# A change to a kernel

A Trainium2 kernel in raw Bass. Each change is traced through the code before it is run; then its result is given, and at the end why.

## The inputs

From the reference program:

~~~python
kernel_name = 'mk_prb_d1_jaxref_r4_1e84d6'
_drawn_inputs = setup_inputs
def setup_inputs(seed: int=0):
    np.random.seed(seed)
    _w = jnp.asarray
    def _L0_attn_setup():
        import jax, jax.numpy as jnp
        import numpy as np
        N_HEADS = 16
        HEAD_DIM = 64
        ROPE_THETA = 10000.0
        EPS = 1e-06
        def _rmsnorm(x, w):
            rms = jnp.sqrt(jnp.mean(jnp.square(x), axis=-1, keepdims=True) + EPS)
            return x / rms * w
        def _rope(x, cos, sin):
            x1, x2 = jnp.split(x, 2, axis=-1)
            return jnp.concatenate([x1 * cos - x2 * sin, x1 * sin + x2 * cos], axis=-1)
        key = jax.random.key(seed)
        ks = jax.random.split(key, 3)
        B, T, C = (2, 512, 256)
        x = jax.random.normal(ks[0], (B, T, C), dtype=jnp.float32)
        wqkv = jax.random.normal(ks[1], (3 * N_HEADS * HEAD_DIM, C), dtype=jnp.float32) * C ** (-0.5)
        wo = jax.random.normal(ks[2], (C, N_HEADS * HEAD_DIM), dtype=jnp.float32) * (N_HEADS * HEAD_DIM) ** (-0.5)
        q_norm_w = jnp.ones((HEAD_DIM,), dtype=jnp.float32)
        k_norm_w = jnp.ones((HEAD_DIM,), dtype=jnp.float32)
        return {'x': x, 'wqkv': wqkv, 'wo': wo, 'q_norm_w': q_norm_w, 'k_norm_w': k_norm_w}
    _L0_attn_in = _L0_attn_setup()
    def _L0_ffn_setup():
        import jax, jax.numpy as jnp
        import numpy as np
        B, S, H, E = (2, 2048, 256, 8)
        SCALE = 0.5
        key = jax.random.key(seed)
        k1, k2 = jax.random.split(key)
        x = jax.random.normal(k1, (B, S, H), dtype=jnp.float32)
        gate_w = jax.random.normal(k2, (E, H), dtype=jnp.float32) * 0.02
        coeff = SCALE * (1.0 + 0.05 * jnp.arange(E, dtype=jnp.float32))
        expert_w = coeff[:, None, None] * jnp.eye(H, dtype=jnp.float32)
        return {'x': x, 'gate_w': gate_w, 'expert_w': expert_w}
    _L0_ffn_in = _L0_ffn_setup()
    _d = {'L0_attn_x': _L0_attn_in['x'], 'L0_attn_wqkv': _L0_attn_in['wqkv'], 'L0_attn_wo': _L0_attn_in['wo'], 'L0_attn_q_norm_w': _L0_attn_in['q_norm_w'], 'L0_attn_k_norm_w': _L0_attn_in['k_norm_w'], 'L0_ffn_gate_w': _L0_ffn_in['gate_w'], 'L0_ffn_expert_w': _L0_ffn_in['expert_w']}
    _x0 = _d['L0_attn_x']
    _d['L0_attn_x'] = jax.random.normal(jax.random.fold_in(jax.random.key(seed), 1), (16, 512, 256), dtype=_x0.dtype)
    del _x0
    return _d
def setup_inputs(seed=0):
    import zlib
    import numpy as np
    out = dict(_drawn_inputs(seed))
    spreads = {'L0_attn_q_norm_w': (1.0, 0.6), 'L0_attn_k_norm_w': (1.0, 0.6)}
    factors = {}
    for name, (base, spread) in spreads.items():
        noise = np.random.default_rng([zlib.crc32(name.encode()), seed]).standard_normal(out[name].shape)
        drawn = base * np.exp(spread * noise) if base else spread * noise
        out[name] = jnp.asarray(drawn.astype(out[name].dtype))
    for name, factor in factors.items():
        out[name] = (out[name] * factor).astype(out[name].dtype)
    return out
~~~

## The kernel

This version passes the check below. Parts that the changes do not touch are left out, as marked.

~~~python
from contextlib import ExitStack
from functools import lru_cache
import numpy as np
import concourse.bass as bass
from concourse import mybir
from concourse.alu_op_type import AluOpType as ALU
ACT = mybir.ActivationFunctionType
AX = mybir.AxisListType
F32 = mybir.dt.float32
F32R = mybir.dt.float32r
BF16 = mybir.dt.bfloat16
U32 = mybir.dt.uint32
I32 = mybir.dt.int32
P = 128
HEADS = 16
D = 64
HEADS_OF_PAIR = 2
PAIRS = HEADS // HEADS_OF_PAIR
SCALE = D ** -0.5
RMS_EPS = 1e-6
LN_EPS = 1e-5
MASKED = -1e30
TERMS = ((0, 0), (0, 1), (1, 0))
ITEMS = (1, 3, 2, 0)
BANKS = 4
GROUP = 2
DEPTH = 3
LAST = (1, 1, 1, 2, 2, 2, 3, 3, 3, 4, 4, 4, 5, 5, 5)
STATS_PAIR = 4
NORM_PAIR = 5
XT_PAIR = 6
START_PAIR = 1
CHOOSE_PAIR = 7
class Seen:
    def __init__(self, eng):
        self.eng, self.n = eng, {}
    def __call__(self, sem, by=1):
        self.n[sem] = self.n.get(sem, 0) + by
        return self.n[sem]
def block_program(nc, x, wqkv_t, wo_t, norm_w, rope_cos, rope_sin, expert_t, out):
    B, T, C = x.shape
    NT = T // P
    NC = C // P
    E = expert_t.shape[2]
    PW = 2 * D
    U = B * PAIRS
    G = B // GROUP
    GT = GROUP * NT
    NS = GT + E - 1
    assert PW == P and E == PAIRS and C == 2 * P and T == 512 and B % GROUP == 0 and GROUP == 2
    x_rows = x.rearrange("b (t p) c -> b p t c", p=P)
    out_rows = out.rearrange("b (t p) c -> b p t c", p=P)
    with ExitStack() as ctx:
        def sb(name, shape, dt=F32):
            return ctx.enter_context(nc.sbuf_tensor(name, shape, dt))
        def sem(name):
            return ctx.enter_context(nc.semaphore(name))
        w_qkv = sb("w_qkv", [P, 2, NC, E + PAIRS * 3 * PW], F32R)
        w_out = sb("w_out", [P, 2, PAIRS, C], F32R)
        t_cos = sb("t_cos", [P, NT, 2, D])
        t_sin = sb("t_sin", [P, NT, 2, D])
        nw = sb("nw", [P, 2, D])
        ident = sb("ident", [P, P])
        ident_b = sb("ident_b", [P, P], BF16)
        mask_b = sb("mask_b", [P, P], BF16)
        counts_i = sb("counts_i", [P, NS], I32)
        tile_no = sb("tile_no", [P, NS])
        thresholds = sb("thresholds", [P, GT])
        tri_b = sb("tri_b", [P, P], BF16)
        ones_b = sb("ones_b", [P, P], BF16)
        before = sb("before", [P, E, E])
        neg_half = sb("neg_half", [P, 2, 4])
        xin = sb("xin", [P, NT, C])
        xn = sb("xn", [P, GROUP, NT, C])
        acc = sb("acc", [P, 4, NT, C])
        xn_t = sb("xn_t", [P, 2, NC, T], F32R)
        ln_stat = sb("ln_stat", [P, NT, 6])
        ln_mv = sb("ln_mv", [P, NT, 2])
        ln_ve = sb("ln_ve", [P, NT])
        ln_rstd = sb("ln_rstd", [P, NT])
        top = sb("top", [P, NT, 8])
        top_i = sb("top_i", [P, NT, 8], U32)
        chosen = sb("chosen", [P, NT])
        onehot = sb("onehot", [P, GT, E])
        onehot_b = sb("onehot_b", [P, (GT + 1) * E], BF16)
        rank = sb("rank", [P, GT + 1, E])
        filled = sb("filled", [P, E, GT])
        tiles_of_e = sb("tiles_of_e", [P, E])
        earlier = sb("earlier", [P, E, E])
        first_tile = sb("first_tile", [P, E])
        end_tile = sb("end_tile", [P, E])
        passed = sb("passed", [P, NS, E])
        tile_expert = sb("tile_expert", [P, NS])
        tile_expert_i = sb("tile_expert_i", [P, 2, NS], I32)
        slot_of_e = sb("slot_of_e", [P, GT, E])
        slot = sb("slot", [P, GT])
        slot_i = sb("slot_i", [P, 2, GT], U32)
        w_tile = sb("w_tile", [P, DEPTH, 2, NC, C], F32R)
        x_rows_s = sb("x_rows_s", [P, DEPTH, C])
        x_cols_s = sb("x_cols_s", [P, DEPTH, 2, NC, P], F32R)
        y_rows_s = sb("y_rows_s", [P, 2, C])
        y_back = sb("y_back", [P, NT, C])
        scores_g = sb("scores_g", [P, NT, E])
        qk_cos = sb("qk_cos", [P, 2, 2 * PW])
        qk_sin = sb("qk_sin", [P, 2, 2 * PW])
        qk_rot = sb("qk_rot", [P, NT, 2 * PW])
        qk_sq = sb("qk_sq", [P, 2, 4, D + 1])
        ss = sb("ss", [P, NT, 4])
        rms_inv = sb("rms_inv", [P, NT, 4])
        v = sb("v", [P, 3, NT, PW])
        q_t = sb("q_t", [P, 2, T], F32R)
        k_t = sb("k_t", [P, 2, T], F32R)
        prob = sb("prob", [P, 2, sum(range(1, NT + 1)) * P])
        prob_t = sb("prob_t", [P, 2, NT, T])
        neg_max = sb("neg_max", [P, NT, 2])
        row_sum = sb("row_sum", [P, 2, NT, 2])
        sum_inv = sb("sum_inv", [P, NT, 2])
        o_t = sb("o_t", [P, 2, 4, T], F32R)
        w_dram = nc.dram_tensor("w_dram", [E, P, 2, NC, C], F32).ap()
        x_dram = [nc.dram_tensor(f"x_dram{n}", [NS * P, C], F32).ap() for n in range(2)]
        y_dram = [nc.dram_tensor(f"y_dram{n}", [NS * P, C], F32).ap() for n in range(2)]
        ps_s = [ctx.enter_context(nc.psum_tensor(f"ps_s{i}", [P, 2, 512], F32)) for i in range(2)]
        ps_g = [ctx.enter_context(nc.psum_tensor(f"ps_g{i}", [P, 512], F32)) for i in range(BANKS)]
        s_consts_pool = sem("s_consts_pool")
        s_tables = sem("s_tables")
        s_x_first = sem("s_x_first")
        s_w_hi = sem("s_w_hi")
        s_iota_dve = sem("s_iota_dve")
        s_pool_self = sem("s_pool_self")
        s_dve_self = sem("s_dve_self")
        s_masks_pe = sem("s_masks_pe")
        w_loaded = [sem(f"w_loaded{i}") for i in range(6)]
        s_w_free = sem("s_w_free")
        s_x_loaded = sem("s_x_loaded")
        s_x_free = sem("s_x_free")
        s_var_pool = sem("s_var_pool")
        s_rstd_dve = sem("s_rstd_dve")
        s_xn_pe = sem("s_xn_pe")
        s_xt = sem("s_xt")
        s_xt_hi = sem("s_xt_hi")
        s_xt_lo = sem("s_xt_lo")
        s_gate = sem("s_gate")
        s_qkv = sem("s_qkv")
        s_sums = sem("s_sums")
        s_v = sem("s_v")
        s_products = sem("s_products")
        s_rot = sem("s_rot")
        s_scaled = sem("s_scaled")
        s_qk_t = sem("s_qk_t")
        s_qk_hi = sem("s_qk_hi")
        s_qk_lo = sem("s_qk_lo")
        s_scores = sem("s_scores")
        s_max = sem("s_max")
        s_prob = sem("s_prob")
        s_pt = sem("s_pt")
        s_prob_t = sem("s_prob_t")
# ... lines 157 to 192 left out
        def live(u):
            return 0 <= u < U
        def pair_of(u):
            return u % PAIRS
        def batch_of(u):
            return u // PAIRS
        def gate_cols(u):
            return E if pair_of(u) == 0 else 0
        def tile(t):
            return slice(t * P, (t + 1) * P)
        def width(k):
            return (ITEMS[k] + 1) * P
        def turns_x(u):
            return pair_of(u) == XT_PAIR and 0 <= batch_of(u) and batch_of(u) + 1 < B
        def ranks_in(u):
            return batch_of(u) // GROUP if live(u) and u % (GROUP * PAIRS) == PAIRS - 1 else None
        def slots_in(u):
            return ranks_in(u - 1)
        @lru_cache(None)
        def sorted_tiles(u):
            found = []
            for g in range(G):
                for s in range(NS):
                    if u == (U - 6 + LAST[s] if g == G - 1 else min(U - 6, g * GROUP * PAIRS + 13 + s)):
                        found.append(g * NS + s)
            return tuple(found)
        def back_in(u):
            for b in range(B):
                g, half = divmod(b, GROUP)
                if u == (U + half if g == G - 1 else g * GROUP * PAIRS + 28 + 3 * half):
                    return b
            return None
        def added_in(u):
            for b in range(B):
                g, half = divmod(b, GROUP)
                if u == (U + 1 + half if g == G - 1 else min(U, g * GROUP * PAIRS + 30 + 3 * half)):
                    return b
            return None
        def projection(u):
            if not 3 <= u < U + 3:
                return None
            return divmod(u - 3, 2)
        def prob_at(k):
            return sum(width(n) for n in range(k))
        def narrow(k):
            return ITEMS[k] <= 1
        def pt_parts(k):
            return ((0, 2),) if narrow(k) else ((0, 1), (1, 2))
        def pt_count(u, k, part):
            return sum(len(pt_parts(n)) for n in range(NT)) * u + sum(len(pt_parts(n)) for n in range(k)) + part + 1
# ... lines 243 to 273 left out
        def uses_until(u):
            return NC if u < -1 else uses_until(u - 1) + len(uses(u - 1))
        def g_bank(u, use):
            return (uses_until(u) + uses(u).index(use)) % BANKS
        def qkv_bank(u, t):
            return g_bank(u - 1 if t >= 3 else u - 2, f"qkv{t}")
        def qk_bank(u, n):
            return g_bank(u - 1, ("kt", "qt")[n])
        def xt_bank(b, c):
            return g_bank((b - 1) * PAIRS + XT_PAIR, f"xt{c}") if b else c
        def row_parts(b):
            return (slice(0, 2), slice(2, NT)) if b == B - 1 else (slice(0, NT),)
        def scatters(u):
            for n in range(3):
                g = slots_in(u - 1 - n)
                if g is not None and g < G - 1:
                    return g, range(3 * n, min(3 * n + 3, GT))
            for n in range(2):
                g = slots_in(u - n)
                if g == G - 1:
                    return g, range(NT * n, NT * n + NT)
            return None
        def gathers(u):
            found = []
            for n in range(2):
                b = back_in(u - n)
                if b is not None and b < B - GROUP:
                    found.append((b, range(2 * n, 2 * n + 2)))
                elif b is not None and n == 0:
                    found.append((b, range(NT)))
            return found
        def gathered(b):
            return xn[:, b % GROUP, :, :] if b >= B - GROUP else y_back[:, :, :]
        def back_sem(b):
            return (s_y_last[b % GROUP], 16 * NT) if b >= B - GROUP else (s_y_back[b % 2], NT * loads(b))
        def loads(i, of=2):
            return 16 * (i // of + 1)
        staged = (prob_t[:, :, :, :].rearrange("p a t n -> p (a t n)"), prob[:, :, :].rearrange("p h n -> p (h n)"),
                  acc[:, 0:2, :, :].rearrange("p a t c -> p (a t c)"))
        def weight_chunks():
            stop = (0, E + 3 * PW, E + PAIRS * 3 * PW // 2, E + PAIRS * 3 * PW)
            places = ((0, 0), (0, stop[1]), (0, 2 * stop[1]), (0, stop[1] + stop[2]), (1, 0), (2, 0))
            for n, (to, at) in enumerate(places):
                c, first, last = n % NC, stop[n // NC], stop[n // NC + 1]
                yield w_qkv[:, :, c, first:last], wqkv_t[:, c, first:last], staged[to][:, at:at + last - first]
        wo_raw = acc[:, 2:4, :, :].rearrange("p a t (n c) -> p (a t n) c", c=C)
        we_raw = y_back[:, :, :].rearrange("p (n k) c -> p n k c", n=2)
        @block.sync
        def _(sp):
            sp.dma_start(xin[:, :, :], x_rows[0]).then_inc(s_x_first, 16)
            for n, (dst, src, raw) in enumerate(weight_chunks()):
                if n == 2:
                    for dst, table in ((nw[:, :, :], norm_w), (t_cos[:, :, 0, :], rope_cos), (t_sin[:, :, 0, :], rope_sin)):
                        sp.dma_start(dst, table).then_inc(s_consts_pool, 16)
                sp.dma_start(raw, src).then_inc(w_loaded[n], 16)
            sp.dma_start(wo_raw, wo_t).then_inc(s_wo_loaded, 16)
            sp.wait_ge(s_x_zero, 1)
            for n in range(2):
                sp.dma_start(x_dram[n].rearrange("(s p) c -> p s c", p=P),
                             xn[:, 1, 0:1, :].to_broadcast([P, NS, C])).then_inc(s_zeroed, 16)
            for e in range(2):
                sp.dma_start(we_raw[:, e, :, :], expert_t[:, :, e, :]).then_inc(s_we_loaded[e], 16)
            def fetch(i):
                g, s = divmod(i, NS)
                if i >= DEPTH:
                    sp.wait_ge(s_xs_t, i - DEPTH + 1)
                    sp.wait_ge(s_expert, i - DEPTH + 1)
                sp.wait_ge(s_scattered, 16 * GT * (g + 1))
                sp.dma_start(x_rows_s[:, i % DEPTH, :], x_dram[g % 2][s * P:(s + 1) * P, :])\
                    .then_inc(s_xs_loaded[i % DEPTH], 16)
                sp.wait_ge(s_tiles, g + 1)
                for n in range(2):
                    sp.wait_ge(s_we_stored[n], 16 * E // 2)
                e = sp.value_load(tile_expert_i[0:1, g % 2, s:s + 1], min_val=0, max_val=E - 1)
                sp.dma_start(w_tile[:, i % DEPTH, :, :, :].rearrange("p a c n -> p (a c n)").bitcast(F32),
                             w_dram[bass.ds(e, 1), :, :, :, :].rearrange("e p a c n -> p (e a c n)"))\
                    .then_inc(s_w_tile[i % DEPTH], 16)
            def store(i):
                g, s = divmod(i, NS)
                sp.wait_ge(s_ys, i + 1)
                sp.dma_start(y_dram[g % 2][s * P:(s + 1) * P, :], y_rows_s[:, i % 2, :]).then_inc(s_y_stored[i % 2], 16)
            def unit(u):
                if 0 <= u < E:
                    sp.wait_ge(s_we_split, u + 1)
                    sp.dma_start(w_dram[u], w_tile[:, u % 2, :, :, :].bitcast(F32)).then_inc(s_we_stored[u % 2], 16)
                    if u + 2 < E:
                        sp.dma_start(we_raw[:, u % 2, :, :], expert_t[:, :, u + 2, :]).then_inc(s_we_loaded[u % 2], 16)
                b = batch_of(u)
                if live(u) and pair_of(u) == START_PAIR and b + 1 < B:
                    sp.wait_ge(s_x_free, b + 1)
                    sp.dma_start(xin[:, :, :], x_rows[b + 1]).then_inc(s_x_loaded, 16)
                if u == E + 2:
                    for i in range(DEPTH):
                        fetch(i)
                for i in sorted_tiles(u):
                    store(i)
                    if i + DEPTH < G * NS:
                        fetch(i + DEPTH)
                b = added_in(u)
                if b is not None:
                    for n, rows in enumerate(row_parts(b)):
                        sp.wait_ge(s_y_added, b + 1 + n)
                        sp.dma_start(out_rows[b][:, rows, :], acc[:, b % 4, rows, :]).then_inc(s_out_stored[b % 2], 16)
            for u in units:
                unit(u)
            for n in range(2):
                sp.wait_ge(s_out_stored[n], 16 * (B // 2 + n))
        @block.gpsimd
        def _(pool):
            seen = Seen(pool)
            pool.memset(ident[:, :], 0.0)
            pool.memset(ident_b[:, :], 0.0)
            pool.memset(mask_b[:, :], 0.0)
            pool.memset(tri_b[:, :], 0.0)
            pool.memset(ones_b[:, :], 1.0)
            pool.memset(before[:, :, :], 0.0)
            pool.memset(onehot_b[:, GT * E:], 0.0)
            pool.memset(xn[:, 1, 0, :], 0.0).then_inc(s_x_zero, 1)
            pool.memset(neg_half[:, :, :], -0.5)
            pool.memset(qk_sq[:, :, :, D:D + 1], D * RMS_EPS)
            pool.iota(counts_i[:, :], [[1, NS]], base=0, channel_multiplier=0).then_inc(s_pool_self, 1)
            pool.wait_ge(s_pool_self, seen(s_pool_self))
            for m in (ident, ident_b):
                pool.affine_select(out=m[:, :], in_=m[:, :], compare_op=ALU.not_equal, fill=1.0,
                                   base=0, pattern=[[-1, P]], channel_multiplier=1)
            pool.affine_select(out=mask_b[:, :], in_=mask_b[:, :], compare_op=ALU.is_ge, fill=MASKED,
                               base=0, pattern=[[-1, P]], channel_multiplier=1)
            pool.affine_select(out=tri_b[:, :], in_=tri_b[:, :], compare_op=ALU.is_ge, fill=1.0,
                               base=0, pattern=[[-1, P]], channel_multiplier=1).then_inc(s_masks_pe, 1)
            pool.affine_select(out=before[:, :, :], in_=before[:, :, :], compare_op=ALU.is_ge, fill=1.0,
                               base=0, pattern=[[-1, E], [1, E]], channel_multiplier=0)
            pool.tensor_copy(tile_no[:, :], counts_i[:, :]).then_inc(s_iota_dve, 1)
            def row_deviations(b):
                pool.wait_ge(s_var_pool, b + 1)
                pool.tensor_tensor(ln_rstd[:, :], ln_ve[:, :], neg_half[:, 0, :], ALU.pow).then_inc(s_rstd_dve, 1)
            def rotate(u, t):
                cos, sin, rot = [y.rearrange("p (h two d) -> p h two d", two=2, d=D // 2)
                                 for y in (qk_cos[:, t % 2, :], qk_sin[:, t % 2, :], qk_rot[:, t, :])]
                pool.wait_ge(s_products, NT * u + t + 1)
                for a in range(2):
                    r = pool.tensor_tensor(rot[:, :, a, :], cos[:, :, a, :], sin[:, :, 1 - a, :], ALU.add)
                r.then_inc(s_rot, 1)
            def scale(u, ts):
                pool.wait_ge(s_sums, NT * u + ts[-1] + 1)
                pool.tensor_tensor(rms_inv[:, ts[0]:ts[-1] + 1, :], ss[:, ts[0]:ts[-1] + 1, :], neg_half[:, :, :],
                                   ALU.pow).then_inc(s_pool_self, 1)
                pool.wait_ge(s_pool_self, seen(s_pool_self))
                for t in ts:
                    rot = qk_rot[:, t, :].rearrange("p (n d) -> p n d", d=D)
                    r = pool.tensor_tensor(rot, rot, rms_inv[:, t, :].unsqueeze(2).to_broadcast([P, 4, D]), ALU.mult)
                return r
            def scatter_rows(g, ts):
                pool.wait_ge(s_slots, g + 1)
                if g == 0 and ts.start == 0:
                    pool.wait_ge(s_zeroed, 32)
                for t in ts:
                    pool.indirect_dma_start(x_dram[g % 2], bass.IndirectOffsetOnAxis(ap=slot_i[:, g % 2, t:t + 1], axis=0),
                                            xn[:, t // NT, t % NT, :], None).then_inc(s_scattered, 16)
            def gather_rows(b, ts):
                g, half = divmod(b, GROUP)
                for n in range(2):
                    pool.wait_ge(s_y_stored[n], 16 * ((NS * (g + 1) + 1 - n) // 2))
                if 1 <= b < B - GROUP:
                    pool.wait_ge(s_y_added, b)
                for t in ts:
                    at = slot_i[:, g % 2, half * NT + t:half * NT + t + 1]
                    pool.indirect_dma_start(gathered(b)[:, t, :], None, y_dram[g % 2],
                                            bass.IndirectOffsetOnAxis(ap=at, axis=0)).then_inc(back_sem(b)[0], 16)
            def unit(u):
                if live(u + 1):
                    if u >= 0:
                        pool.wait_ge(s_qk_t, 2 * (u + 1))
                    rotate(u + 1, 0)
                    rotate(u + 1, 1)
                    scale(u + 1, (0, 1))
                    rotate(u + 1, 2)
                    rotate(u + 1, 3)
                    scale(u + 1, (2, 3)).then_inc(s_scaled, 1)
                if live(u) and pair_of(u) == STATS_PAIR and batch_of(u) + 1 < B:
                    row_deviations(batch_of(u) + 1)
                if scatters(u):
                    scatter_rows(*scatters(u))
                for b, ts in gathers(u):
                    gather_rows(b, ts)
            row_deviations(0)
            pool.wait_ge(s_consts_pool, 48)
            pool.tensor_scalar(nw[:, 0, :], nw[:, 0, :], SCALE * D, None, ALU.mult)
            for table in (t_cos, t_sin):
                r = pool.tensor_copy(table[:, :, 1, :], table[:, :, 0, :])
            r.then_inc(s_pool_self, 1)
            pool.wait_ge(s_pool_self, seen(s_pool_self))
            for table in (t_cos, t_sin):
                for t in range(NT):
                    r = pool.tensor_tensor(table[:, t, :, :], table[:, t, :, :], nw[:, :, :], ALU.mult)
            r.then_inc(s_tables, 1)
            for u in units:
                unit(u)
        @block.scalar
        def _(act):
            def take_xt(b):
                for c in range(NC):
                    act.wait_ge(s_xt, NC * b + c + 1)
                    act.activation(xn_t[:, 0, c, :], ps_g[xt_bank(b, c)][:, :], ACT.Copy).then_inc(s_xt_hi, 1)
            def take_qkv(u, t):
                gate = gate_cols(u)
                ps = ps_g[qkv_bank(u, t)][:, gate:]
                n = NT * u + t
                act.wait_ge(s_qkv, n + 1)
                if n >= 2:
                    act.wait_ge(s_sums, n - 1)
                act.activation(qk_sq[:, t % 2, :, 0:D], ps[:, 0:2 * PW].rearrange("p (n d) -> p n d", d=D), ACT.Square)
                if gate:
                    act.activation(scores_g[:, t, :], ps_g[qkv_bank(u, t)][:, 0:E], ACT.Copy).then_inc(s_gate, 1)
                act.activation(v[:, u % 3, t, :], ps[:, 2 * PW:3 * PW], ACT.Copy).then_inc(s_v, 1)
            def take_qk(u):
                for n, dst in enumerate((k_t, q_t)):
                    act.wait_ge(s_qk_t, 2 * u + n + 1)
                    act.activation(dst[:, 0, :], ps_g[qk_bank(u, n)][:, :], ACT.Copy).then_inc(s_qk_hi, 1)
            def softmax(u, k):
                i, w, n = ITEMS[k], width(k), NT * u + k
                act.wait_ge(s_max, n + 1)
                if n == 0:
                    act.wait_ge(s_w_free, 6)
                for h in range(HEADS_OF_PAIR):
                    r = act.activation(prob[:, h, prob_at(k):prob_at(k) + w], ps_s[n % 2][:, h, 0:w], ACT.Exp, bias=neg_max[:, i, h:h + 1],
                                       scale=1.0, accum_out=row_sum[:, u % 2, k, h:h + 1])
                    r.then_inc(s_prob, 1)
            def take_pt(u, k):
                i, w = ITEMS[k], width(k)
                if u == 0 and k == 0:
                    act.wait_ge(s_w_free, 4)
                for part, (h0, h1) in enumerate(pt_parts(k)):
                    act.wait_ge(s_pt, pt_count(u, k, part))
                    act.activation(prob_t[:, h0:h1, 0:i + 1, tile(i)],
                                   ps_g[g_bank(u + k // 2, f"pt{k}.{part}")][:, 0:(h1 - h0) * w].rearrange("p (h j q) -> p h j q",
                                                                                                 h=h1 - h0, q=P),
                                   ACT.Copy).then_inc(s_prob_t, 1)
            def scale_probs(u, k):
                n, w = NT * u + k, width(k)
                act.wait_ge(s_inv, 2 * u + k // 2 + 1)
                for h in range(HEADS_OF_PAIR):
                    r = act.activation(prob[:, h, prob_at(k):prob_at(k) + w], prob[:, h, prob_at(k):prob_at(k) + w], ACT.Copy, scale=sum_inv[:, k, h:h + 1])
                r.then_inc(s_narrow, 1)
            def split_weights(n):
                act.wait_ge(s_wo_loaded, 16)
                act.activation(w_out[:, 0, n, :], wo_raw[:, n, :], ACT.Copy)
                act.wait_ge(s_we_loaded[n % 2], loads(n))
                if n >= 2:
                    act.wait_ge(s_we_stored[n % 2], loads(n - 2))
                act.activation(w_tile[:, n % 2, 0, :, :], we_raw[:, n % 2, :, :], ACT.Copy).then_inc(s_split_hi, 1)
            def take_o(u):
                act.wait_ge(s_o, u + 1)
                act.activation(o_t[:, 0, u % 4, :], ps_g[g_bank(u + 1, "o")][:, :], ACT.Copy).then_inc(s_o_hi, 1)
            def take_xs(u, i):
                act.wait_ge(s_xs_t, i + 1)
                act.activation(x_cols_s[:, i % DEPTH, 0, :, :].rearrange("p c t -> p (c t)"), ps_g[g_bank(u, f"xs{i}")][:, 0:C],
                               ACT.Copy).then_inc(s_xs_hi, 1)
            def take_ys(u, i):
                act.wait_ge(s_expert, i + 1)
                if i >= 2:
                    act.wait_ge(s_y_stored[i % 2], loads(i - 2))
                act.activation(y_rows_s[:, i % 2, :], ps_g[g_bank(u, f"ex{i}")][:, 0:C], ACT.Copy).then_inc(s_ys, 1)
# ... lines 536 to 573 left out
                    take_qkv(u + 2, 1)
                if live(u):
                    softmax(u, 3)
                if live(u + 2):
                    take_qkv(u + 2, 2)
                if live(u):
                    scale_probs(u, 3)
                    take_pt(u, 1)
            def high_weights(n):
                dst, src, raw = tuple(weight_chunks())[n]
                act.wait_ge(w_loaded[n], 16)
                act.activation(dst[:, 0, :], raw, ACT.Copy).then_inc(s_w_hi, 1)
            high_weights(0)
            high_weights(1)
            take_xt(0)
            for u in units:
                unit(u)
        @block.tensor
        def _(pe):
            until = [() for _ in range(BANKS)]
            def bank(i, *released):
                for sem, n in until[i]:
                    pe.wait_ge(sem, n)
                until[i] = released
                return ps_g[i]
            def product(ps, lhs, rhs, parts):
                for c in parts:
                    for a, b in TERMS:
                        r = pe.matmul(ps, lhs(a, c), rhs(b, c), start=(c == parts[0] and (a, b) == TERMS[0]),
                                      stop=(c == parts[-1] and (a, b) == TERMS[-1]))
                return r
            def transpose_xn(b):
                pe.wait_ge(s_xn_pe, b + 1)
                for c in range(NC):
                    ps = bank(xt_bank(b, c), (s_xt_lo, NC * b + c + 1))
                    for t in range(NT):
                        r = pe.transpose(ps[:, tile(t)], xn[:, b % GROUP, t, tile(c)], ident[:, :])
                    r.then_inc(s_xt, 1)
            def qkv(u, t):
                b, gate = batch_of(u), gate_cols(u)
                at = E - gate + pair_of(u) * 3 * PW
                if pair_of(u) == 0 and t == 0:
                    pe.wait_ge(s_xt_lo, NC * (b + 1))
                if u in (1, PAIRS // 2) and t == 0:
                    pe.wait_ge(s_w_free, 4 if u == 1 else 6)
                n = NT * u + t
                product(bank(qkv_bank(u, t), (s_products, n + 1))[:, 0:gate + 3 * PW], lambda a, c: xn_t[:, a, c, tile(t)],
                        lambda w, c: w_qkv[:, w, c, at:at + gate + 3 * PW], range(NC)).then_inc(s_qkv, 1)
            def transpose_xs(u, i):
                pe.wait_ge(s_xs_loaded[i % DEPTH], loads(i, DEPTH))
                ps = bank(g_bank(u, f"xs{i}"), (s_xs_lo, i + 1))
                for c in range(NC):
                    r = pe.transpose(ps[:, tile(c)], x_rows_s[:, i % DEPTH, tile(c)], ident[:, :])
                r.then_inc(s_xs_t, 1)
            def expert(u, i):
                pe.wait_ge(s_xs_lo, i + 1)
                pe.wait_ge(s_w_tile[i % DEPTH], loads(i, DEPTH))
                product(bank(g_bank(u, f"ex{i}"), (s_ys, i + 1))[:, 0:C], lambda a, c: x_cols_s[:, i % DEPTH, a, c, :],
                        lambda w, c: w_tile[:, i % DEPTH, w, c, :], range(NC)).then_inc(s_expert, 1)
            def ranks(u):
                g, n = ranks_in(u), (GT + 1) * E
                pe.wait_ge(s_onehot, GROUP * (g + 1))
                ps = bank(g_bank(u, "rank"), (s_rank_taken, g + 1))
                pe.matmul(ps[:, 0:n], tri_b[:, :], onehot_b[:, :], start=True, stop=False, skip_group_check=True)
                for back in range(1, GT + 1):
                    r = pe.matmul(ps[:, back * E:n], ones_b[:, :], onehot_b[:, 0:n - back * E], start=False,
                                  stop=(back == GT), skip_group_check=True)
                r.then_inc(s_rank, 1)
            def project(u):
                group, half = projection(u)
                pe.wait_ge(s_o_lo, 2 * group + 2)
                pe.wait_ge(s_wo_split, pair_of(2 * group) + 2)
                ps = bank(g_bank(u, "proj"), (s_proj_added, u - 2))
                for t in (2 * half, 2 * half + 1):
                    r = product(ps[:, (t % 2) * C:(t % 2 + 1) * C], lambda a, n: o_t[:, a, (2 * group + n) % 4, tile(t)],
                                lambda w, n: w_out[:, w, pair_of(2 * group + n), :], range(2))
                r.then_inc(s_proj, 1)
            def transpose_qk(u):
                pe.wait_ge(s_scaled, u + 1)
                for n in range(2):
                    ps = bank(qk_bank(u, n), (s_qk_lo, 2 * u + n + 1))
                    for t in range(NT):
                        r = pe.transpose(ps[:, tile(t)], qk_rot[:, t, tile(1 - n)], ident[:, :])
                    r.then_inc(s_qk_t, 1)
            def scores(u, k0):
                n0 = NT * u + k0
                if k0 == 0:
                    pe.wait_ge(s_qk_lo, 2 * (u + 1))
                if n0 >= 2:
                    pe.wait_ge(s_prob, 2 * n0)
                for n in (n0, n0 + 1):
                    i = ITEMS[n - NT * u]
                    for h in range(HEADS_OF_PAIR):
                        pe.matmul(ps_s[n % 2][:, h, tile(i)], ident_b[:, :], mask_b[:, :], start=True, stop=False,
                                  skip_group_check=True)
                for n in (n0, n0 + 1):
                    i, w = ITEMS[n - NT * u], width(n - NT * u)
                    for m, (a, b) in enumerate(TERMS):
                        for h in range(HEADS_OF_PAIR):
                            rows = slice(h * D, (h + 1) * D)
                            r = pe.matmul(ps_s[n % 2][:, h, 0:w], q_t[rows, a, tile(i)], k_t[rows, b, 0:w],
                                          start=False, stop=(m == 2), skip_group_check=True)
                    r.then_inc(s_scores, 1)
            def transpose_probs(u, k):
                n = NT * u + k
                pe.wait_ge(s_narrow if narrow(k) else s_wide, 2 * u + k // 2 + 1)
                for part, (h0, h1) in enumerate(pt_parts(k)):
                    ps = bank(g_bank(u + k // 2, f"pt{k}.{part}"), (s_prob_t, pt_count(u, k, part)))
                    for h in range(h0, h1):
                        for j in range(ITEMS[k] + 1):
                            r = pe.transpose(ps[:, tile((h - h0) * (ITEMS[k] + 1) + j)], prob[:, h, prob_at(k) + j * P:prob_at(k) + (j + 1) * P], ident[:, :])
                    r.then_inc(s_pt, 1)
            def values(u):
                pe.wait_ge(s_prob_t, pt_count(u, NT - 1, 0))
                ps = bank(g_bank(u + 1, "o"), (s_o_lo, u + 1))
                for j in range(NT):
                    for h in range(HEADS_OF_PAIR):
                        rows = slice(h * D, (h + 1) * D)
                        r = pe.matmul(ps[rows, j * P:], v[:, u % 3, j, rows], prob_t[:, h, j, j * P:],
                                      start=(j == 0), stop=(j == NT - 1), skip_group_check=True)
                r.then_inc(s_o, 1)
            def unit(u):
                tiles = sorted_tiles(u)
                if live(u):
                    scores(u, 0)
                if live(u - 1):
                    transpose_probs(u - 1, 2)
                    transpose_probs(u - 1, 3)
                for i in tiles[0:2]:
                    transpose_xs(u, i)
                if live(u + 1):
                    qkv(u + 1, 3)
                if live(u - 1):
                    values(u - 1)
                for i in tiles[0:1]:
                    expert(u, i)
                for i in tiles[2:3]:
                    transpose_xs(u, i)
                if live(u):
                    scores(u, 2)
                for i in tiles[1:3]:
                    expert(u, i)
                if turns_x(u):
                    transpose_xn(batch_of(u) + 1)
                if projection(u):
                    project(u)
                if live(u + 1):
                    transpose_qk(u + 1)
                if live(u + 2):
                    qkv(u + 2, 0)
                if live(u):
                    transpose_probs(u, 0)
                if live(u + 2):
                    qkv(u + 2, 1)
                    qkv(u + 2, 2)
                if ranks_in(u) is not None:
                    ranks(u)
                if live(u):
                    transpose_probs(u, 1)
            pe.wait_ge(s_masks_pe, 1)
            transpose_xn(0)
            pe.wait_ge(s_w_free, 2)
            for u in units:
                unit(u)
        @block.vector
        def _(dve):
            seen = Seen(dve)
            def own(r):
                r.then_inc(s_dve_self, 1)
                dve.wait_ge(s_dve_self, seen(s_dve_self))
            def row_stats(b):
                if b >= 1:
                    dve.wait_ge(s_x_loaded, 16 * b)
                for t in range(NT):
                    r = dve.bn_stats(ln_stat[:, t, :], xin[:, t, :])
                own(r)
                for t in range(NT):
                    r = dve.bn_aggr(ln_mv[:, t, :], ln_stat[:, t, :])
                own(r)
                dve.tensor_scalar(ln_ve[:, :], ln_mv[:, :, 1], LN_EPS, None, ALU.add).then_inc(s_var_pool, 1)
            def normalise_x(b):
                dve.wait_ge(s_rstd_dve, b + 1)
                if b == 1:
                    dve.wait_ge(s_zeroed, 32)
                if b >= GROUP:
                    dve.wait_ge(s_scattered, 16 * GT * (b // GROUP))
                for t in range(NT):
                    r = dve.tensor_scalar(xn[:, b % GROUP, t, :], xin[:, t, :], ln_mv[:, t, 0:1], ln_rstd[:, t:t + 1],
                                          ALU.subtract, ALU.mult)
                r.then_inc(s_xn_pe, 1)
            def take_xt(b):
                for c in range(NC):
                    dve.wait_ge(s_xt_hi, NC * b + c + 1)
                    dve.tensor_tensor(xn_t[:, 1, c, :], ps_g[xt_bank(b, c)][:, :],
                                      xn_t[:, 0, c, :].bitcast(F32), ALU.subtract).then_inc(s_xt_lo, 1)
            def start_rows(b):
                if b >= 4:
                    dve.wait_ge(s_out_stored[b % 2], loads(b - 4))
                dve.tensor_tensor(acc[:, b % 4, :, :], xin[:, :, :], xn[:, b % GROUP, :, :], ALU.add).then_inc(s_x_free, 1)
            def choose(b):
# ... lines 774 to 780 left out
                own(dve.tensor_copy(chosen[:, :], top_i[:, :, 0]))
                at = b % GROUP * NT
                for t in range(NT):
                    r = dve.tensor_scalar(onehot[:, at + t, :], tile_no[:, 0:E], chosen[:, t:t + 1], None, ALU.is_equal)
                own(r)
                dve.tensor_copy(onehot_b[:, at * E:(at + NT) * E], onehot[:, at:at + NT, :].rearrange("p t e -> p (t e)"))\
                    .then_inc(s_onehot, 1)
            def take_rank(u):
                g = ranks_in(u)
                dve.wait_ge(s_rank, g + 1)
                dve.tensor_copy(rank[:, :, :].rearrange("p t e -> p (t e)"), ps_g[g_bank(u, "rank")][:, 0:(GT + 1) * E])\
                    .then_inc(s_rank_taken, 1)
# ... lines 793 to 805 left out
            def find_tiles(g):
                own(dve.tensor_tensor(end_tile[:, :], first_tile[:, :], tiles_of_e[:, :], ALU.add))
                own(dve.tensor_tensor(passed[:, :, :], tile_no[:, :].unsqueeze(2).to_broadcast([P, NS, E]),
                                      end_tile[:, :].unsqueeze(1).to_broadcast([P, NS, E]), ALU.is_ge))
                own(dve.tensor_reduce(tile_expert[:, :], passed[:, :, :], AX.X, ALU.add))
                own(dve.tensor_scalar(tile_expert[:, :], tile_expert[:, :], float(E - 1), None, ALU.min))
                dve.tensor_copy(tile_expert_i[:, g % 2, :], tile_expert[:, :]).then_inc(s_tiles, 1)
            def take_xs(u, i):
                dve.wait_ge(s_xs_hi, i + 1)
                dve.tensor_tensor(x_cols_s[:, i % DEPTH, 1, :, :].rearrange("p c t -> p (c t)"),
                                  ps_g[g_bank(u, f"xs{i}")][:, 0:C],
                                  x_cols_s[:, i % DEPTH, 0, :, :].rearrange("p c t -> p (c t)").bitcast(F32), ALU.subtract)\
                    .then_inc(s_xs_lo, 1)
            def add_experts(b, rows):
                dve.wait_ge(*back_sem(b))
                dve.wait_ge(s_proj_added, PAIRS * b + (PAIRS if rows.stop == NT else PAIRS - 1))
                dve.tensor_tensor(acc[:, b % 4, rows, :], acc[:, b % 4, rows, :], gathered(b)[:, rows, :], ALU.add)\
                    .then_inc(s_y_added, 1)
            def split_weights(n):
                dve.wait_ge(s_split_hi, n + 1)
                dve.tensor_tensor(w_out[:, 1, n, :], wo_raw[:, n, :], w_out[:, 0, n, :].bitcast(F32), ALU.subtract)\
                    .then_inc(s_wo_split, 1)
                dve.tensor_tensor(w_tile[:, n % 2, 1, :, :], we_raw[:, n % 2, :, :], w_tile[:, n % 2, 0, :, :].bitcast(F32),
                                  ALU.subtract).then_inc(s_we_split, 1)
            def rope_products(u, t):
                n, gate = NT * u + t, gate_cols(u)
                dve.wait_ge(s_v, n + 1)
                if n >= 2:
                    dve.wait_ge(s_rot, n - 1)
                src = ps_g[qkv_bank(u, t)][:, gate:gate + 2 * PW].rearrange("p (n h d) -> p n h d", n=2, h=2)
                for dst, table in ((qk_cos, t_cos), (qk_sin, t_sin)):
                    r = dve.tensor_tensor(dst[:, t % 2, :].rearrange("p (n h d) -> p n h d", n=2, h=2), src,
                                          table[:, t, :, :].unsqueeze(2).to_broadcast([P, 2, 2, D]), ALU.mult)
                r.then_inc(s_products, 1)
                dve.tensor_reduce(ss[:, t, :], qk_sq[:, t % 2, :, :], AX.X, ALU.add).then_inc(s_sums, 1)
            def take_qk(u):
                for n, dst in enumerate((k_t, q_t)):
                    dve.wait_ge(s_qk_hi, 2 * u + n + 1)
                    dve.tensor_tensor(dst[:, 1, :], ps_g[qk_bank(u, n)][:, :], dst[:, 0, :].bitcast(F32), ALU.subtract)\
                        .then_inc(s_qk_lo, 1)
            def row_max(u, k):
                i, w = ITEMS[k], width(k)
                dve.wait_ge(s_scores, NT * u + k + 1)
                dve.tensor_reduce(neg_max[:, i, :], ps_s[(NT * u + k) % 2][:, :, 0:w], AX.X, ALU.max, negate=True).then_inc(s_max, 1)
            def scale_probs(u, k0):
                dve.wait_ge(s_prob, 2 * (NT * u + k0 + 2))
                dve.reciprocal(sum_inv[:, k0:k0 + 2, :], row_sum[:, u % 2, k0:k0 + 2, :]).then_inc(s_inv, 1)
                dve.wait_ge(s_inv, 2 * u + k0 // 2 + 1)
                for k in (k0, k0 + 1):
                    if not narrow(k):
                        n, w = NT * u + k, width(k)
                        for h in range(HEADS_OF_PAIR):
                            r = dve.tensor_scalar(prob[:, h, prob_at(k):prob_at(k) + w], prob[:, h, prob_at(k):prob_at(k) + w], sum_inv[:, k, h:h + 1], None,
                                                  ALU.mult)
                        r.then_inc(s_wide, 1)
            def take_o(u):
                dve.wait_ge(s_o_hi, u + 1)
                dve.tensor_tensor(o_t[:, 1, u % 4, :], ps_g[g_bank(u + 1, "o")][:, :], o_t[:, 0, u % 4, :].bitcast(F32), ALU.subtract)\
                    .then_inc(s_o_lo, 1)
            def take_projection(u):
                group, half = projection(u)
                b, i = batch_of(2 * group), g_bank(u, "proj")
                rows = slice(2 * half, 2 * half + 2)
                dve.wait_ge(s_proj, u - 2)
                if u >= 5:
                    dve.wait_ge(s_proj_added, u - 4)
                dve.tensor_tensor(acc[:, b % 4, rows, :], ps_g[i][:, :].rearrange("p (t c) -> p t c", c=C),
                                  acc[:, b % 4, rows, :], ALU.add).then_inc(s_proj_added, 1)
            def unit(u):
                tiles = sorted_tiles(u)
# ... lines 876 to 915 left out
                if b is not None:
                    for rows in row_parts(b):
                        add_experts(b, rows)
                if live(u + 1):
                    take_qk(u + 1)
# ... lines 921 to 933 left out
            def low_weights(n):
                dst, src, raw = tuple(weight_chunks())[n]
                dve.wait_ge(s_w_hi, n + 1)
                dve.tensor_tensor(dst[:, 1, :], raw, dst[:, 0, :].bitcast(F32), ALU.subtract)\
                    .then_inc(s_w_free, 1)
# ... lines 939 to 947 left out
            for u in units:
                unit(u)
def rope_tables(T, half):
    f = np.float32
    expo = (np.arange(0, 2 * half, 2, dtype=f) / f(2 * half)).astype(np.float64)
    inv = (1.0 / (10000.0 ** expo).astype(f).astype(np.float64)).astype(f)
    ang = (np.arange(T, dtype=f)[:, None] * inv).astype(np.float64)
    return np.cos(ang).astype(f), np.sin(ang).astype(f)
def kernel(**inputs):
# ... lines 957 to 959 left out
    B, T, C = x.shape
# ... lines 961 to 977 left out
    arrays = {f"in_{k}": np.ascontiguousarray(a) for k, a in arrays.items()}
    nc = bacc.Bacc("TRN2", target_bir_lowering=False, num_devices=1)
    args = [nc.dram_tensor(k, a.shape, mybir.dt.from_np(a.dtype), kind="ExternalInput").ap() for k, a in arrays.items()]
    args.append(nc.dram_tensor("out", x.shape, F32, kind="ExternalOutput").ap())
# ... lines 982 to 985 left out
~~~

## The check

Each version is built for the chip and then run in the instruction-level simulator with its race detector on. The run must end, and the outputs must be finite and agree with the reference within bounds. A version can fail by a data race, a semaphore race, a deadlock, NaN or inf, wrong values, a read of memory that it has not written, or a refusal by the build. The simulator fills memory that was never written with NaN and refuses most reads of bytes that still belong to an earlier tile.

## Change 1, to the kernel above

~~~diff
--- before.py
+++ after.py
@@ -63,6 +63,8 @@
         ident = sb("ident", [P, P])
         ident_b = sb("ident_b", [P, P], BF16)
         mask_b = sb("mask_b", [P, P], BF16)
+        ident_x = sb("ident_x", [P, P], BF16)
+        mask_x = sb("mask_x", [P, P], BF16)
         counts_i = sb("counts_i", [P, NS], I32)
         tile_no = sb("tile_no", [P, NS])
         thresholds = sb("thresholds", [P, GT])
@@ -384,6 +386,8 @@
             pool.memset(ident[:, :], 0.0)
             pool.memset(ident_b[:, :], 0.0)
             pool.memset(mask_b[:, :], 0.0)
+            pool.memset(ident_x[:, :], 0.0)
+            pool.memset(mask_x[:, :], 0.0)
             pool.memset(tri_b[:, :], 0.0)
             pool.memset(ones_b[:, :], 1.0)
             pool.memset(before[:, :, :], 0.0)
@@ -398,6 +402,17 @@
                                    base=0, pattern=[[-1, P]], channel_multiplier=1)
             pool.affine_select(out=mask_b[:, :], in_=mask_b[:, :], compare_op=ALU.is_ge, fill=MASKED,
                                base=0, pattern=[[-1, P]], channel_multiplier=1)
+            pool.affine_select(out=ident_x[:, 0:D], in_=ident_x[:, 0:D], compare_op=ALU.not_equal, fill=1.0,
+                               base=-D, pattern=[[-1, D]], channel_multiplier=1)
+            pool.affine_select(out=ident_x[:, D:P], in_=ident_x[:, D:P], compare_op=ALU.not_equal, fill=1.0,
+                               base=0, pattern=[[-1, D]], channel_multiplier=1)
+            pool.affine_select(out=mask_x[:, 0:D], in_=mask_x[:, 0:D], compare_op=ALU.is_ge, fill=MASKED,
+                               base=-D, pattern=[[-1, D]], channel_multiplier=1)
+            pool.affine_select(out=mask_x[:, D:P], in_=mask_x[:, D:P], compare_op=ALU.is_ge, fill=MASKED,
+                               base=0, pattern=[[-1, D]], channel_multiplier=1).then_inc(s_pool_self, 1)
+            pool.wait_ge(s_pool_self, seen(s_pool_self))
+            pool.affine_select(out=mask_x[:, D:P], in_=mask_x[:, D:P], compare_op=ALU.is_ge, fill=MASKED,
+                               base=D - 1, pattern=[[0, D]], channel_multiplier=-1)
             pool.affine_select(out=tri_b[:, :], in_=tri_b[:, :], compare_op=ALU.is_ge, fill=1.0,
                                base=0, pattern=[[-1, P]], channel_multiplier=1).then_inc(s_masks_pe, 1)
             pool.affine_select(out=before[:, :, :], in_=before[:, :, :], compare_op=ALU.is_ge, fill=1.0,
@@ -661,11 +676,14 @@
                     pe.wait_ge(s_qk_lo, 2 * (u + 1))
                 if n0 >= 2:
                     pe.wait_ge(s_prob, 2 * n0)
-                for n in (n0, n0 + 1):
-                    i = ITEMS[n - NT * u]
-                    for h in range(HEADS_OF_PAIR):
-                        pe.matmul(ps_s[n % 2][:, h, tile(i)], ident_b[:, :], mask_b[:, :], start=True, stop=False,
-                                  skip_group_check=True)
+                for half in range(2):
+                    for n in (n0, n0 + 1):
+                        at = ITEMS[n - NT * u] * P
+                        for h in range(HEADS_OF_PAIR):
+                            ident_h, mask_h = ((ident_b, mask_b), (ident_x, mask_x))[h]
+                            rows = slice((h ^ half) * D, (h ^ half) * D + D)
+                            pe.matmul(ps_s[n % 2][:, h, at + half * D:at + P], ident_h[rows, :], mask_h[rows, half * D:P],
+                                      start=(half == 0), stop=False, skip_group_check=True)
                 for n in (n0, n0 + 1):
                     i, w = ITEMS[n - NT * u], width(n - NT * u)
                     for m, (a, b) in enumerate(TERMS):
~~~

### Trace

1. The diff, hunk by hunk.
- Hunk 1: two new SBUF tensors `ident_x`, `mask_x`, [128, 128] bf16, 256 bytes per partition each.
- Hunk 2: two Pool memsets zero them.
- Hunk 3: five Pool `affine_select` fill them, with one more increment and wait on `s_pool_self`.
- Hunk 4: in `scores`, one K=128 mask matmul per (n, h) becomes two K=64 matmuls into `ps_s[n % 2][:, h, ...]`, rows `(h ^ half) * D`, `start=(half == 0)`.

2. Space. Growth is 512 bytes per partition; the total depends on the builder's reservations and is not formed here.

3. Pool ordering. Both memsets come before `pool.iota(...).then_inc(s_pool_self, 1)` and the wait at count 1. The fifth select rereads `mask_x[:, D:P]`, which the fourth wrote. The fourth increments, and `seen(s_pool_self)` returns 2. Later waits take their numbers from the same counter, so each shifts by one together with the increments. Selects one to four write disjoint column ranges. All five precede the `tri_b` select carrying `s_masks_pe`, and PE runs `pe.wait_ge(s_masks_pe, 1)` before any unit. Every select works partition-wise, so no Q7 core reads another core's partitions. The Pool side is ordered.

4. Meaning of the select, from the existing mask. The value is base + p − j; where the comparison holds the input stays, otherwise the fill is written. `mask_b[p, j]` is 0 for p ≥ j and MASKED for j > p, the causal mask with query p and key j. `ident_b` is 1 at p = j.

5. New contents.
- `ident_x[:, 0:64]`: value p − 64 − j, 1 at p = j + 64.
- `ident_x[:, 64:128]`: with local j', 1 at p = j', so at column p + 64.
- `mask_x[:, 0:64]`: 0 where p − 64 ≥ j. Rows 64..127 hold the triangle for query p − 64.
- `mask_x[:, 64:128]`: the fourth select gives 0 where p ≥ j'. The fifth has value 63 − p and fills rows 64..127 with MASKED. Rows 0..63 keep the triangle.

6. The four products, out[m, c] = Σ lhsT[k, m] · rhs[k, c].
- h=0, half=0, rows 0:64: `ident_b[0:64]` sends k to m = k, giving `mask_b[0:64, 0:128]` on queries 0..63 and zeros on 64..127.
- h=0, half=1, rows 64:128: queries 64..127 get `mask_b[64:128, 64:128]` on columns at+64.., queries 0..63 get +0.
- h=1, half=0, rows 64:128: k → m = k − 64; queries 0..63 get the triangle in columns 0:64 and MASKED in 64:128.
- h=1, half=1, rows 0:64: k → m = k + 64; queries 64..127 get the triangle in columns 64:128.
Queries 64..127 against keys 0..63 stay 0, as causality needs. All four reproduce `mask_b`. Shapes agree: output width 128 or 64 equals the rhs width, and both operands start on the same partition, 0 or 64.

7. Written bits. `ps_s[i]` is [128, 2, 512] fp32, so each (n % 2, h) is one 2 KiB bank: four banks. The Trainium skill, PSUM — Partial Sum Buffer, states that a first matmul clears the bits of its bank on the quadrants written. Each bank receives exactly one `start=True`, in half 0, with M = 128, which sets bits on at..at+128. Half 1 accumulates on at+64..at+128. Score matmuls then add on the diagonal tile and overwrite the cleared columns 0..at. For u=0, k0=0: n=0 has at=128, w=256; n=1 has at=384, w=512. For k0=2: at=256 and at=0. The last column is 512, inside the bank. On values alone the result is unchanged.

8. Row tiles per bank. Before the change each bank saw one full-array mask matmul and then K=64 score matmuls on `rows = slice(h * D, ...)` only: head 0 banks from rows 0:64, head 1 banks from rows 64:128. One partial row tile per bank. PE order now, for u=0, k0=0:
- 1: ps_s0 h0, rows 0:64, columns 128:256
- 2: ps_s0 h1, rows 64:128
- 3: ps_s1 h0, rows 0:64
- 4: ps_s1 h1, rows 64:128
- 5: ps_s0 h0, rows 64:128, columns 192:256
- 6: ps_s0 h1, rows 0:64
- 7: ps_s1 h0, rows 64:128
- 8: ps_s1 h1, rows 0:64
- 9: score, ps_s0 h0, rows 0:64, columns 0:256
- 10: score, ps_s0 h1, rows 64:128

9. Does anything separate 1 from 5, or 5 from 9? All write the same bank, all 128 partitions, overlapping columns 192:256, from different row tiles. No `then_inc` is attached to matmuls 1 to 8 and no `pe.wait_ge` stands between them; the only waits, `s_qk_lo` and `s_prob`, are ahead of the loop. The same PSUM page says different row tiles may not access one bank at the same time, that software must synchronise them, and that two such writes raise the collision error.

10. Does queue order supply it? The Trainium skill, TensorE: Matmul & The Clock Gate, states that matmuls start and end in program order, but also that matmuls on different row tiles run concurrently, a few nanoseconds apart. Matmul 3 shares rows 0:64 with 1 and stands between 1 and 5, which may keep them apart in time. That is spacing, not a stated guarantee that 1 has drained before 5 writes. The pair 5 and 9, and 6 and 10, have the same standing. The interleaving shows the author relied on distance, and the suspicion stays open as an unordered same-bank pair.

11. Removed block. It carried no waits or increments. `s_scores` still increments on the last score matmul of each n, so `row_max` and `softmax` counts hold. Reuse of `ps_s` is still behind `pe.wait_ge(s_prob, 2 * n0)`. The last trip, u=127, k0=2, repeats the pattern of step 8 with at=256 and at=0. The left-out lines do not enter any of these steps.

12. Weighing. Masks, written bits and semaphore counts close. What remains is the pair of PE writes from rows 0:64 and rows 64:128 into one bank with no semaphore between, present on every schedule from the first `scores(0, 0)`. A refusal at build is a lesser possibility, and a pass would need the three intervening matmuls to count as ordering. The forecast is a PSUM bank conflict between matmuls 1 and 5 on `ps_s0`, head 0.

Verdict before the run: it fails with a data race (chance of passing: 36 in 100).

### Result

The version failed with a data race.

~~~text
PsumBankConflict: PSUM bank conflict (core 0): PE WRITE(ps_s0) and the earlier PE WRITE(ps_s0) both use PSUM bank 0, partitions 0-31, and nothing orders them: the earlier instruction is PE instruction #59 and engine PE is only synchronized with PE instructions through #40. PSUM collision: two Tensor Engine matmuls from different row tiles (stationary operands at SBUF partitions 0 and 64, tiling mode 64x128) write the same PSUM bank quadrant (partitions 0-127 and 0-127) without ordering. The PE array runs different row tiles of one tiling mode concurrently; on trn2 this is NRT error 1004 (PSUM_COLLISION) at 4 or more fp32 columns per matmul and silently wrong sums at 1-2 columns.
Prior Instruction I-13948 :  PE Matmult wait:S[s_qk_lo]>=2 out=[dt.float32@ps_s0_set+128:[[1024, 128], [1, 128]]] in=[dt.bfloat16@mask_b_set:[[128, 64], [1, 128]], dt.bfloat16@ident_b_set:[[128, 64], [1, 128]]] start_tensor_calc=True stop_tensor_calc=False tile_size=(64, 128) tile_position=(0, 0) 
Current Instruction I-13952 :  PE Matmult out=[dt.float32@ps_s0_set+192:[[1024, 128], [1, 64]]] in=[dt.bfloat16@mask_b_set+8256:[[128, 64], [1, 64]], dt.bfloat16@ident_b_set+8192:[[128, 64], [1, 128]]] start_tensor_calc=False stop_tensor_calc=False tile_size=(64, 128) tile_position=(64, 0) 
~~~

## Trying a fix

Step 9 found it: I-13948 at `tile_position=(0, 0)` and I-13952 at `(64, 0)` are its matmuls 1 and 5, on `ps_s0` head 0. `rows` with `h ^ half` set it off. Each bank needs one row tile, `h * D`; the tables already hold both halves there.

~~~diff
--- before.py
+++ after.py
@@ -681,6 +681,6 @@
                         at = ITEMS[n - NT * u] * P
                         for h in range(HEADS_OF_PAIR):
-                            ident_h, mask_h = ((ident_b, mask_b), (ident_x, mask_x))[h]
-                            rows = slice((h ^ half) * D, (h ^ half) * D + D)
+                            ident_h, mask_h = ((ident_b, mask_b), (ident_x, mask_x))[h ^ half]
+                            rows = slice(h * D, (h + 1) * D)
                             pe.matmul(ps_s[n % 2][:, h, at + half * D:at + P], ident_h[rows, :], mask_h[rows, half * D:P],
                                       start=(half == 0), stop=False, skip_group_check=True)
~~~

Mask and score matmuls of head `h` now share one row tile, so queue order suffices in each bank. In half 1, head 0 takes `ident_x[0:64]` with the triangle `mask_x[0:64, 64:128]`, head 1 takes `ident_b[64:128]` with `mask_b[64:128, 64:128]`; both fill queries 64..127 as before. Half 0 is unchanged. No count or space total moves. The remaining risk is an error in the select-built tables or a fault hidden later in the run, which looks small. Chance of passing: 93 in 100.

The patched version passed the check.

The pass confirms that one row tile per `ps_s` bank removes the conflict and that the values agree; the patched version was not run on a chip. The patch cures the fault and adds no wait. It keeps both K=64 halves, the narrower second one and both tables, and gives up no part of the change. "Each bank needs one row tile" is too strong: a semaphore between the row tiles would also order them.

## Why change 1 failed

The rule comes from the message and from the Trainium skill, PSUM — Partial Sum Buffer: two row tiles of one tiling mode may not write one bank quadrant unless software orders them. Before the change, the score matmuls' `slice(h * D, (h + 1) * D)` was the only partial row tile in each bank.

On a chip, both sources give error 1004 for such writes at 4 or more columns, and these are 128 and 64 wide. Whether the matmuls in between keep them apart on hardware is not run.

The trace in hindsight. Steps 8 and 9 decided it, and they hold. The result settles the doubt of steps 10 and 12 for the check: three intervening matmuls do not count as ordering, and the build did not refuse the kernel.

The further pairs of step 10, 5 with 9 and 6 with 10, were not reached; the patched version lacks them, since each bank keeps one row tile. Its pass supports the contents of `ident_x` and `mask_x` in step 5, because it reads the same slices. "The author relied on distance" in step 10 was a guess; step 2 formed no space total.

To carry over. When a full-array matmul is split into K=64 halves, list for each PSUM bank the start partition of the operands of every matmul that writes it. Two different row tiles of one tiling mode on one bank quadrant need a completion wait or an explicit drain between them, or else separate banks; matmuls of that mode in between did not count as ordering here.
